# A change to a kernel

A Trainium2 kernel in raw Bass. Each change is traced through the code before it is run; then its result is given, and at the end why.

## The inputs

From the reference program:

~~~python
kernel_name = 'mk_metaformer_d1_conv_nhwc256_r4_10b186'
~~~

The reference program's inputs, by name, type and shape:

~~~text
x: float32 [32, 16, 16, 64]
L0_conv_w_q: float32 [1, 1, 64, 256]
L0_conv_w_k: float32 [1, 1, 64, 256]
L0_conv_w_v: float32 [1, 1, 64, 256]
L0_conv_w_local: float32 [3, 3, 256, 256]
L0_conv_b_local: float32 [256]
L0_conv_w_out: float32 [1, 1, 256, 64]
L0_conv_b_out: float32 [64]
L0_ffn_Wg: float32 [64, 8]
L0_ffn_bg: float32 [8]
L0_ffn_W1: float32 [8, 64, 256]
L0_ffn_b1: float32 [8, 256]
L0_ffn_W2: float32 [8, 256, 64]
L0_ffn_b2: float32 [8, 64]
~~~

## The kernel

This version passes the check below. Parts that the changes do not touch are left out, as marked.

~~~python
import numpy as np
import concourse.bass as bass
from concourse import mybir
from contextlib import ExitStack
F32 = mybir.dt.float32
F16 = mybir.dt.float16
U32 = mybir.dt.uint32
ACT = mybir.ActivationFunctionType
ALU = mybir.AluOpType
AX = mybir.AxisListType
B, HI, WI, C = 32, 16, 16, 64
HEADS, DK, WSZ = 8, 32, 8
HC = HEADS * DK
E, HID = 8, 256
P = 128
WT = WSZ * WSZ
NT = B * HI * WI // P
TG = 4
NG = NT // TG
GT = TG * P
IG = GT // (HI * WI)
PAIRS = HEADS // 2
EP = E // 2
TAPS = 9
PADW = WI + 2
CH = E * HID // P
EPS_C, EPS_T = 1e-6, 1e-5
SCALE = DK ** -0.5
XS = 16.0
WS = 16.0
def at(g, per, extra):
    i, off = g
    static = off * per + extra
    return static if i is None else i * (2 * per) + static
def sh(g, d):
    return (g[0], g[1] + d)
def real(g):
    return g[0] is not None or 0 <= g[1] < NG
def is_step(g, s):
    return g[0] is None and g[1] == s
def tile(g, u):
    return sh(g, u // TG), u % TG
def idx(g, per, extra=0):
    return at(g, per, extra)
def wait(eng, sem, value):
    if isinstance(value, int) and value <= 0:
        return
    eng.wait_ge(sem, value)
def steps(eng, body, first, last):
    for s in range(first, 4):
        body((None, s))
    with eng.Fori(2, NG // 2 - 1) as i:
        body((i, 0))
        body((i, 1))
    for s in range(NG - 2, last + 1):
        body((None, s))
def expert(c):
    return 2 * (c // 4) + c % 2, (c % 4) // 2
N2 = NT - 4 * TG
TP = (TAPS + 1) // 2
QT = NT // 4
GATE = 21
def program(nc, x, w_q, w_k, w_v, w_local, b_local, w_out, b_out, wg, bg, w1, b1, w2, b2, out):
    ctx = ExitStack()
    with ctx:
        def sb(name, shape, dt=F32):
            return ctx.enter_context(nc.sbuf_tensor(name, shape, dt))
        def sem(name):
            return ctx.enter_context(nc.semaphore(name))
        ident = sb("ident", [P, P])
# ... lines 71 to 76 left out
        wqT = sb("wqT", [DK, HEADS, 2, C])
        wkT = sb("wkT", [DK, HEADS, C])
        wvTh = sb("wvTh", [DK, HEADS, C])
        wvT = sb("wvT", [P, 2, C])
        wloc = sb("wloc", [P, 2, TAPS, HC])
        wo_sb = sb("wo_sb", [P, 2, C])
        wo_h = sb("wo_h", [DK, HEADS, C])
        vl = sb("vl", [P, TP, HC])
        vlT = sb("vlT", [P, TP, 2, P])
        rows = sb("rows", [23, P])
        cols = sb("cols", [P, 23])
        ybias = sb("ybias", [P, 1])
# ... lines 89 to 92 left out
        cv32 = sb("cv32", [C, TAPS * C])
        cv = sb("cv", [P, TAPS, 2, C], F16)
# ... lines 95 to 143 left out
        banks = [ctx.enter_context(nc.psum_tensor(f"bank{i}", [P, 512], F32)) for i in range(8)]
        wqkv_in = sem("wqkv_in")
        wout_in = sem("wout_in")
        wlocs = sem("wlocs")
        rows_in = sem("rows_in")
# ... lines 149 to 151 left out
        wT_done = sem("wT_done")
        qk_ready = sem("qk_ready")
        v_ready = sem("v_ready")
        g_done = sem("g_done")
        g_ready = sem("g_ready")
        wvo_done = sem("wvo_done")
        wvo_ready = sem("wvo_ready")
        vl_done = sem("vl_done")
        vl_ready = sem("vl_ready")
        cols_done = sem("cols_done")
        cols_ready = sem("cols_ready")
        vlT_done = sem("vlT_done")
        vlT_ready = sem("vlT_ready")
        cw_done = sem("cw_done")
        cw_ready = sem("cw_ready")
        ybias_ready = sem("ybias_ready")
        cv_ready = sem("cv_ready")
        cv_in = sem("cv_in")
        gatew_ready = sem("gatew_ready")
        dself = sem("dself")
# ... lines 172 to 225 left out
        out_tiles = out.rearrange("(t p) d -> p t d", p=P)
        dots = [banks[0], banks[1]]
        ptb, zb = banks[2], banks[3]
        attb = banks[4]
        BTA, BTB, X16, XT32, A0, A1, YT, A2, A3 = range(9)
        turn = [banks[5 + k % 3] for k in range(9)]
        a_turn = (A0, A1, A2, A3)
        hidb = [banks[i] for i in range(4)]
        outb = [banks[4], banks[5]]
        ring = [banks[6], banks[7]]
        vltb = [banks[0], banks[2], banks[3]]
        def w1_part(u):
            return slice(u * E * HID // 4, (u + 1) * E * HID // 4)
        def half(bank):
            return bank[:, 0:256].bitcast(F16)
        @block.sync
        def _(sp):
            sp.dma_start(wq_sb[:], w_q[0, 0]).then_inc(wqkv_in, 16)
            sp.dma_start(wk_sb[:], w_k[0, 0]).then_inc(wqkv_in, 16)
            sp.dma_start(wv_sb[:], w_v[0, 0]).then_inc(wqkv_in, 16)
            sp.dma_start(x_sb[:, 0:QT, :], x_tiles[:, 0:QT, :]).then_inc(xl[0], 16)
            for k in range(2):
                sp.dma_start(wloc[:, k], w_local.rearrange("a b i o -> i (a b) o")[k * P:(k + 1) * P]).then_inc(wlocs, 16)
            sp.dma_start(rows[0:16, :], b1.rearrange("e (k n) -> (e k) n", n=P)).then_inc(rows_in, 16)
            sp.dma_start(rows[16:20, :], b2.rearrange("(p e) n -> p (e n)", e=2)).then_inc(rows_in, 16)
            sp.dma_start(rows[20:22, :], b_local.rearrange("(k n) -> k n", n=P)).then_inc(rows_in, 16)
            for k in range(2):
                sp.dma_start(rows[22:23, k * C:(k + 1) * C], b_out.unsqueeze(0)).then_inc(rows_in, 16)
            for q in range(1, 4):
                sp.dma_start(x_sb[:, q * QT:(q + 1) * QT, :], x_tiles[:, q * QT:(q + 1) * QT, :]).then_inc(xl[q], 16)
            sp.dma_start(bg_sb[:], bg.unsqueeze(0).broadcast_to([P, E])).then_inc(ffnw, 16)
            for h in range(2):
                sp.dma_start(wg_sb[h * C:(h + 1) * C, :], wg).then_inc(ffnw, 16)
            for h in range(2):
                sp.dma_start(w1_sb[h * C:(h + 1) * C, :].rearrange("c (e n) -> c e n", e=E),
                             w1.rearrange("e c n -> c e n")).then_inc(ffnw, 16)
            sp.dma_start(w2_sb[:], w2.rearrange("e (k n) c -> n e k c", n=P)).then_inc(ffnw, 16)
            sp.wait_ge(cv_ready, 2)
            sp.dma_start(cv[C:P], cv[0:C]).then_inc(cv_in, 16)
            def body(g):
                prv = sh(g, -1)
                if real(prv):
                    b = prv[1] % 2
                    wait(sp, out_ready, at(prv, 1, 1))
                    sp.dma_start(out_tiles[:, bass.ds(idx(prv, TG), TG), :], ob[:, b]).then_inc(stored[b], 16)
            steps(sp, body, 0, NG)
            for b in range(2):
                sp.wait_ge(stored[b], 16 * (NG // 2))
        @block.gpsimd
        def _(pool):
            nc.gpsimd.memset(ident[:], 0.0).then_inc(pself, 1)
            nc.gpsimd.iota(iota8[:], [[1, E]], base=0, channel_multiplier=0,
                           allow_small_or_imprecise_dtypes=True).then_inc(idn, 1)
# ... lines 279 to 281 left out
            pool.wait_ge(idn, 2)
            nc.gpsimd.tensor_copy(ident16[:], ident[:]).then_inc(idn, 1)
            nc.gpsimd.memset(xsp[:], 0.0).then_inc(zeroed, 1)
            nc.gpsimd.memset(bd[:], 0.0).then_inc(zeroed, 1)
            def body(g):
                for u in range(TG):
                    t, v = tile(g, u)
                    if not real(t):
                        continue
                    wait(pool, rs_ready, at(t, TG, v + 1))
                    wait(pool, pt_done, at(t, TG, v - 1))
                    nc.gpsimd.tensor_tensor(pn[:, v % 2, :].rearrange("p (h j) -> p h j", h=HEADS), pe_[:, v % 2],
                                            rs[:, v % 2].unsqueeze(2).broadcast_to([P, HEADS, WT]),
                                            ALU.mult).then_inc(pn_ready, 1)
            steps(pool, body, 0, NG - 1)
            def experts(g):
                if not real(g):
                    return
                b = g[1] % 2
                wait(pool, f_done, at(g, 1, -1))
                wait(pool, yw_ready, at(g, EP, 2))
                nc.gpsimd.tensor_tensor(acc[:, b], yw[:, 0], yw[:, 1], ALU.add).then_inc(acc_ready, 1)
                for p in (2, 3):
                    wait(pool, yw_ready, at(g, EP, p + 1))
                    wait(pool, acc_ready, at(g, 3, p - 1))
                    nc.gpsimd.tensor_tensor(acc[:, b], acc[:, b], yw[:, p], ALU.add).then_inc(acc_ready, 1)
            steps(pool, experts, 0, NG - 1)
        @block.scalar
        def _(act):
            act.dma_start(wo_h[:], w_out[0, 0].rearrange("(h d) o -> d h o", d=DK)).then_inc(wout_in, 16)
            act.dma_start(wo_sb[:], w_out[0, 0].rearrange("(k i) o -> i k o", i=P)).then_inc(wout_in, 16)
            act.wait_ge(wT_done, 1)
            nc.scalar.copy(wkT[:], banks[1][0:DK, :].rearrange("p (h c) -> p h c", h=HEADS)).then_inc(qk_ready, 1)
            act.wait_ge(wT_done, 2)
            nc.scalar.copy(wvTh[:], banks[2][0:DK, :].rearrange("p (h c) -> p h c", h=HEADS)).then_inc(v_ready, 1)
            nc.scalar.copy(wvT[:], banks[3][:, 0:2 * C].rearrange("p (k c) -> p k c", k=2)).then_inc(v_ready, 1)
            act.wait_ge(sq_in, 1)
            nc.scalar.sqrt(vb[:, 0:QT], va[:, 0:QT]).then_inc(sq_done, 1)
            def gate_tanh(t):
                wait(act, gate_step, at(t, GATE, 7))
                nc.scalar.activation(th[:, t[1] % 2], gap[:, t[1] % 2], ACT.Tanh, scale=0.5).then_inc(tanh_ready, 1)
            def weights_out(t):
                wait(act, wt_done, at(t, 1, 1))
                wait(act, wb_done, at(t, EP, -EP))
                nc.scalar.copy(wdT[:, t[1] % 2], half(ring[1])[0:2 * E]).then_inc(wt_ready, 1)
            def spread_out(t, p):
                wait(act, wb_done, at(t, EP, p + 1))
                wait(act, yw_ready, at(t, EP, -EP))
                nc.scalar.copy(wb[:, t[1] % 2, p], ring[p % 2][:]).then_inc(wb_ready, 1)
            first = (None, 0)
            def body(g):
                nxt = sh(g, 1)
                if is_step(g, 0):
                    for j in range(2):
                        act.wait_ge(vl_done, j + 1)
                        nc.scalar.copy(vl[:, 2 * j:2 * j + 2], banks[2 + j][:].rearrange("p (m o) -> p m o", m=2)).then_inc(vl_ready, 1)
                    act.wait_ge(vl_done, 3)
                    nc.scalar.copy(vl[0:C, TP - 1], banks[4][0:C, 0:HC]).then_inc(vl_ready, 1)
                    for j in range(2):
                        act.wait_ge(vlT_done, j + 1)
                        nc.scalar.copy(vlT[:, 2 * j:2 * j + 2], vltb[j][:].rearrange("p (m a c) -> p m a c", m=2, a=2)).then_inc(vlT_ready, 1)
                    act.wait_ge(vlT_done, 3)
                    nc.scalar.copy(vlT[:, TP - 1, :, 0:C], vltb[2][:, 0:2 * C].rearrange("p (a c) -> p a c", a=2)).then_inc(vlT_ready, 1)
                    act.wait_ge(cw_done, 1)
                    nc.scalar.mul(cv32[:, 0:8 * C], banks[4][0:C, :], WS).then_inc(cw_ready, 1)
                    act.wait_ge(cw_done, 2)
                    nc.scalar.mul(cv32[:, 8 * C:], banks[3][0:C, 0:C], WS).then_inc(cw_ready, 1)
                for u in range(TG):
                    if real(nxt):
                        if u == 1:
                            wait(act, x16_done, at(nxt, 1, 1))
                            wait(act, conv_done, at(nxt, 1, -1))
                            if is_step(nxt, 0):
                                act.wait_ge(zeroed, 1)
                            b = nxt[1] % 2
                            src = half(turn[X16])
                            nc.scalar.copy(xsp[:, b, :, 1:1 + HI, 1:1 + WI],
                                           src.rearrange("p (m y c) -> p m y c", m=IG, y=HI)).then_inc(xsp_ready, 1)
                        if u in (2, 3):
                            for pr in (2 * (u - 2), 2 * (u - 2) + 1):
# ... lines 362 to 364 left out
                                dst = aa[:, nxt[1] % 2, pr, :].rearrange("p (n ty c) -> p ty n c", n=2, c=WSZ)
                                nc.scalar.mul(dst, src[:].rearrange("p (ty n c) -> p ty n c", n=2, c=WSZ),
                                              1.0 / WS).then_inc(a_ready, 1)
                    t, v = tile(g, u)
                    if real(t):
                        wait(act, sub_ready, at(t, TG, v + 1))
                        wait(act, pn_ready, at(t, TG, v - 1))
                        wait(act, sum_ready, at(t, TG, v - 1))
                        nc.scalar.activation(pe_[:, v % 2], sc[:, v % 2], ACT.Exp,
                                             scale=SCALE / XS / XS).then_inc(exp_ready, 1)
                    t, v = tile(g, u - 2)
                    if real(t):
                        wait(act, pt_done, at(t, TG, v + 1))
                        wait(act, z_done, at(t, TG, v - 1))
                        nc.scalar.copy(pt[:, v % 2], ptb[:].rearrange("p (a b) -> p a b", a=PAIRS)).then_inc(pt_ready, 1)
                    t, v = tile(g, u - 3)
                    if real(t):
                        wait(act, z_done, at(t, TG, v + 1))
                        wait(act, att_done, at(t, 1, -1))
                        nc.scalar.copy(zs[:, t[1] % 2, v], zb[:].rearrange("p (a b) -> p a b", a=PAIRS)).then_inc(z_ready, 1)
                    if is_step(g, NG) and u == 0:
                        gate_tanh(first)
                    if is_step(g, NG) and u == 2:
                        weights_out(first)
                    if is_step(g, 2) and u == 1:
                        act.wait_ge(sq_in, 2)
                        nc.scalar.sqrt(vb[:, QT:], va[:, QT:]).then_inc(sq_done, 1)
                    if is_step(g, NG - 2) and u == 1:
                        act.wait_ge(sq_in, 3)
                        nc.scalar.sqrt(vb[:, 0:N2], va[:, 0:N2]).then_inc(sq_done, 1)
                    if is_step(g, 3):
                        act.wait_ge(ffnw, 16 * 6)
                        nc.scalar.mul(w1_hi[:, w1_part(u)], w1_sb[:, w1_part(u)], WS).then_inc(w1_high, 1)
                    prv = sh(g, -1)
                    if u == TG - 1 and real(prv):
                        wait(act, att_done, at(prv, 1, 1))
                        wait(act, yt_done, at(prv, 1, -1))
                        nc.scalar.activation(ys[:, prv[1] % 2, :], attb[:], ACT.Identity, scale=1.0 / (XS * WS), bias=ybias[:, 0:1]).then_inc(y_ready, 1)
                    if is_step(g, NG) and u in (2, 3):
                        spread_out(first, 2 * (u - 2))
                        spread_out(first, 2 * (u - 2) + 1)
            steps(act, body, -1, NG)
            def experts(g):
# ... lines 408 to 411 left out
                for j in range(CH // 2):
                    if real(g):
                        for c in (2 * j, 2 * j + 1):
# ... lines 415 to 417 left out
                            nc.scalar.activation(hh[:, c % 4], hidb[c % 4][:], ACT.Gelu, scale=1.0 / (XS * WS),
                                                 bias=cols[:, 2 * e + k:2 * e + k + 1]).then_inc(gelu_ready, 1)
                    if j == 3 and real(nxt):
                        gate_tanh(nxt)
# ... lines 422 to 428 left out
        def _(dve):
            n = [0]
            def link(ins):
                n[0] += 1
                ins.then_inc(dself, 1)
                dve.wait_ge(dself, n[0])
            def variance(eps, lo, hi):
                me, qe, mo, qo = (st[:, lo:hi, k] for k in (1, 2, 4, 5))
                m, a, b_, v = (t[:, lo:hi] for t in (mean, va, vb, vc))
                link(nc.vector.tensor_tensor(m, me, mo, ALU.add))
                link(nc.vector.tensor_tensor(a, me, mo, ALU.subtract))
                link(nc.vector.tensor_tensor(b_, qe, qo, ALU.add))
                link(nc.vector.tensor_scalar(m, m, 0.5, None, ALU.mult))
                link(nc.vector.tensor_tensor(a, a, a, ALU.mult))
                link(nc.vector.tensor_scalar(b_, b_, 1.0 / C, eps, ALU.mult, ALU.add))
                link(nc.vector.scalar_tensor_tensor(v, a, 0.25, b_, ALU.mult, ALU.add))
                nc.vector.tensor_copy(a, v).then_inc(sq_in, 1)
            def rsqrt(count, lo, hi):
                r, a, b_, v = (t[:, lo:hi] for t in (rstd, va, vb, vc))
                dve.wait_ge(sq_done, count)
                link(nc.vector.reciprocal(r, b_))
                link(nc.vector.tensor_tensor(b_, r, r, ALU.mult))
                link(nc.vector.tensor_tensor(a, b_, v, ALU.mult))
                link(nc.vector.tensor_scalar(a, a, -0.5 * XS, 1.5 * XS, ALU.mult, ALU.add))
                link(nc.vector.tensor_tensor(r, r, a, ALU.mult))
            def statistics(lo, hi):
                dve.wait_ge(xl[lo // QT], 16)
                for v in range(lo, hi):
                    nc.vector.bn_stats(st[:, v, :], x_sb[:, v, :]).then_inc(st1_ready, 1)
            def split_g():
                dve.wait_ge(g_done, 1)
                link(nc.vector.tensor_scalar(g32[:], banks[4][:], WS, None, ALU.mult))
                link(nc.vector.tensor_copy(g_hi[:], g32[:]))
                nc.vector.tensor_tensor(g_lo[:], g32[:], g_hi[:], ALU.subtract).then_inc(g_ready, 1)
            dve.wait_ge(wT_done, 1)
            nc.vector.tensor_copy(wqT[:], banks[0][0:DK, :].rearrange("p (h c) -> p h c", h=HEADS)
                                  .unsqueeze(2).broadcast_to([DK, HEADS, 2, C])).then_inc(qk_ready, 1)
            statistics(0, QT)
            dve.wait_ge(st1_ready, QT)
            variance(EPS_C, 0, QT)
            rsqrt(1, 0, QT)
            def normalise(g, src, dup, hb):
                b = g[1] % 2
                for v in range(TG):
                    o = xn[:, b, v] if dup else xn[:, b, v, 0]
                    i = src[:, idx(g, TG, v), :]
                    if dup:
                        i = i.unsqueeze(1).broadcast_to([P, 2, C])
                    ins = nc.vector.tensor_scalar(o, i, mean[:, bass.ds(idx(g, TG, v), 1)],
                                                  rstd[:, bass.ds(idx(g, TG, v), 1)], ALU.subtract, ALU.mult)
# ... lines 479 to 482 left out
                nc.vector.tensor_tensor(hl[:, b, :, 1, :], xn[:, b, :, 0, :], hl[:, b, :, 0, :],
                                        ALU.subtract).then_inc(norm_ready, 1)
            def gate(t, residual_high=None):
                b = t[1] % 2
                done = [0]
                def step(ins):
                    done[0] += 1
                    ins.then_inc(gate_step, 1)
                def after():
                    wait(dve, gate_step, at(t, GATE, done[0]))
# ... lines 493 to 528 left out
            def second_xs(t):
                wait(dve, xt2_done, at(t, 1, 1))
                wait(dve, h_done, at(t, CH, -CH))
                nc.vector.tensor_copy(xs2[:, t[1] % 2], half(ring[0])).then_inc(xs2_ready, 1)
            first, second = (None, 0), (None, 1)
            def body(g):
                nxt, prv2, nn = sh(g, 1), sh(g, -2), sh(g, 2)
                if is_step(g, -1):
                    split_g()
                    dve.wait_ge(wvo_done, 1)
                    nc.vector.tensor_scalar(wvo[:], banks[0][:, 0:PAIRS * C].rearrange("p (a c) -> p a c", a=PAIRS),
                                            WS, None, ALU.mult).then_inc(wvo_ready, 1)
                if is_step(g, 0):
                    dve.wait_ge(cols_done, 1)
                    nc.vector.tensor_copy(cols[:], banks[1][:, 0:23]).then_inc(cols_ready, 1)
                    link(nc.vector.memset(ybias[:], 0.0))
                    dve.wait_ge(cw_done, 2)
                    dve.wait_ge(cols_ready, 1)
                    nc.vector.tensor_tensor(ybias[0:C, :], banks[1][0:C, 256:257], cols[0:C, 22:23], ALU.add).then_inc(ybias_ready, 1)
                    dve.wait_ge(cw_ready, 2)
                    cvt = cv32[:].rearrange("p (t c) -> p t c", t=TAPS)
                    nc.vector.tensor_copy(cv[0:C, :, 0, :], cvt).then_inc(cv_ready, 1)
                    dve.wait_ge(cv_ready, 1)
                    nc.vector.tensor_tensor(cv[0:C, :, 1, :], cvt, cv[0:C, :, 0, :], ALU.subtract).then_inc(cv_ready, 1)
                if is_step(g, 3):
                    dve.wait_ge(ffnw, 16 * 6)
                    link(nc.vector.tensor_scalar(wg_sb[:], wg_sb[:], WS, None, ALU.mult))
                    link(nc.vector.tensor_copy(wg_hl[:, 0], wg_sb[:]))
                    nc.vector.tensor_tensor(wg_hl[:, 1], wg_sb[:], wg_hl[:, 0], ALU.subtract).then_inc(gatew_ready, 1)
                    dve.wait_ge(idn, 3)
                    nc.vector.tensor_tensor(
                        sel[:].rearrange("k p (e c) -> k (p e) c", e=2),
                        ident[0:2 * E, 0:E].unsqueeze(2).broadcast_to([2 * E, E, C]),
                        ident[0:2 * E, E:2 * E].unsqueeze(2).broadcast_to([2 * E, E, C]), ALU.add).then_inc(gatew_ready, 1)
                for u in range(TG):
                    t, v = tile(g, u)
                    if real(t):
# ... lines 566 to 570 left out
                        nc.vector.tensor_tensor(sc[:, v % 2], src, mx[:, v % 2].unsqueeze(2).broadcast_to([P, HEADS, WT]),
                                                ALU.subtract).then_inc(sub_ready, 1)
                    t, v = tile(g, u - 1)
                    if real(t):
# ... lines 575 to 589 left out
                    if u == 2 and real(prv2):
# ... lines 591 to 594 left out
                        xd = x1[:, bass.ds(idx(prv2, TG), TG), :]
                        nc.vector.tensor_tensor(tmp[:, b], src[:, :, 0], xs, ALU.add).then_inc(x1_ready, 1)
                        wait(dve, x1_ready, at(prv2, 2, 1))
                        nc.vector.tensor_tensor(xd, src[:, :, 1], tmp[:, b], ALU.add).then_inc(x1_ready, 1)
                        wait(dve, x1_ready, at(prv2, 2, 2))
                        for v in range(TG):
                            ins = nc.vector.bn_stats(st[:, idx(prv2, TG, v), :], x1[:, idx(prv2, TG, v), :])
                        ins.then_inc(st_ready, 1)
                    if u == 0 and real(g):
                        for k in range(2):
                            wait(dve, bt_done, at(g, 2, k + 1))
                            wait(dve, z_done, at(g, TG, -TG))
                            nc.vector.tensor_copy(bt[:, g[1] % 2, k * TG:(k + 1) * TG],
                                                  turn[BTA + k][:].rearrange("p (a b) -> p a b", a=TG)).then_inc(bt_ready, 1)
                    if is_step(g, 3):
                        dve.wait_ge(w1_high, u + 1)
                        nc.vector.scalar_tensor_tensor(w1_lo[:, w1_part(u)], w1_sb[:, w1_part(u)], WS, w1_hi[:, w1_part(u)],
                                                       ALU.mult, ALU.subtract).then_inc(w1_ready, 1)
                    if is_step(g, 0) and u > 0:
                        statistics(QT + (u - 1) * QT // 2, QT + u * QT // 2)
                    if is_step(g, 1) and u < 3:
                        statistics(QT + (u + 3) * QT // 2, QT + (u + 4) * QT // 2)
                    if is_step(g, 2) and u == 0:
                        dve.wait_ge(st1_ready, NT)
                        variance(EPS_C, QT, NT)
                    if is_step(g, 2) and u == 2:
                        rsqrt(2, QT, NT)
                    if is_step(g, NG - 2) and u == 0:
                        dve.wait_ge(st_ready, N2 // TG)
# ... lines 624 to 639 left out
            def experts(g):
# ... lines 641 to 644 left out
                def pair_out(t, p):
                    wait(dve, ffn2_done, at(t, CH // 2, 2 * p + 2))
                    wait(dve, wb_ready, at(t, EP, p + 1))
                    wait(dve, acc_ready, at(t, 3, (-2, -2, -1, 0)[p]))
                    nc.vector.scalar_tensor_tensor(yw[:, p], outb[p % 2][:], cols[:, 16 + p:17 + p], wb[:, t[1] % 2, p],
                                                   ALU.add, ALU.mult).then_inc(yw_ready, 1)
                halves = ring[0][:].rearrange("p (t k c) -> p t k c", t=TG, k=2)
                def residual_high():
                    wait(dve, f_done, at(prv, 1, 1))
                    nc.vector.tensor_tensor(tmp[:, prv[1] % 2], halves[:, :, 0], x1[:, bass.ds(idx(prv, TG), TG), :],
                                            ALU.add).then_inc(o_step, 1)
                for j in range(CH // 2):
                    if j == 0:
# ... lines 658 to 665 left out
                    if j == 3:
# ... lines 667 to 670 left out
                        if real(prv):
                            b = prv[1] % 2
                            wait(dve, stored[b], at(sh(prv, -b), 8, 0))
                            wait(dve, o_step, at(prv, 1, 1))
                            nc.vector.tensor_tensor(ob[:, b], halves[:, :, 1], tmp[:, b], ALU.add).then_inc(out_ready, 1)
                    if j == 7 and real(nn):
                        wait(dve, xt2_done, at(nn, 1, -1))
# ... lines 678 to 680 left out
        def _(pe):
# ... lines 682 to 690 left out
            last.then_inc(wT_done, 1)
            pe.wait_ge(qk_ready, 2)
            for h in range(HEADS):
                last = nc.tensor.matmul(banks[4][:, h * C:(h + 1) * C], wqT[:, h].rearrange("p a c -> p (a c)"), wkT[:, h],
                                        start=True, stop=True)
            last.then_inc(g_done, 1)
            pe.wait_ge(v_ready, 2)
            pe.wait_ge(idn, 3)
            pe.wait_ge(wout_in, 32)
            for h in range(HEADS):
                o = (h % 2) * C
                last = nc.tensor.matmul(banks[0][o:o + C, (h // 2) * C:(h // 2 + 1) * C], wvTh[:, h], wo_h[:, h],
                                        start=True, stop=True)
            last.then_inc(wvo_done, 1)
            def conv_weights():
                pe.wait_ge(wlocs, 32)
                for j in range(2):
                    for hf in range(2):
                        for ic in range(2):
                            last = nc.tensor.matmul(banks[2 + j][hf * C:(hf + 1) * C, :], wvT[:, ic],
                                                    wloc[:, ic, 4 * j + hf:4 * j + hf + 3:2, :], start=(ic == 0), stop=(ic == 1))
                    last.then_inc(vl_done, 1)
                pe.wait_ge(g_ready, 1)
                for ic in range(2):
                    last = nc.tensor.matmul(banks[4][0:C, 0:HC], wvT[:, ic], wloc[:, ic, TAPS - 1], start=(ic == 0), stop=(ic == 1))
                last.then_inc(vl_done, 1)
                pe.wait_ge(rows_in, 16 * 5)
                nc.tensor.transpose(banks[1][:, 0:23], rows[:], ident[0:23, 0:23]).then_inc(cols_done, 1)
                pe.wait_ge(wvo_ready, 1)
                for m in range(TP):
                    pe.wait_ge(vl_ready, m // 2 + 1)
                    if m == 2:
                        pe.wait_ge(vl_ready, 3)
                    n = P if m < TP - 1 else C
                    for k in range(2):
                        o = (m % 2) * 2 * P + k * n
                        last = nc.tensor.transpose(vltb[m // 2][:, o:o + n], vl[0:n, m, k * P:(k + 1) * P], ident[0:n, 0:n])
                    if m % 2 == 1 or m == TP - 1:
                        last.then_inc(vlT_done, 1)
                pe.wait_ge(cols_ready, 1)
                for k in range(2):
                    nc.tensor.matmul(banks[1][0:C, 256:257], wo_sb[:, k], cols[:, 20 + k:21 + k], start=(k == 0), stop=(k == 1))
                for k in range(TAPS):
                    pe.wait_ge(vlT_ready, k // 4 + 1)
                    for oc in range(2):
                        last = nc.tensor.matmul(banks[4 if k < 8 else 3][0:C, (k % 8) * C:(k % 8 + 1) * C],
                                                vlT[:, k // 2, oc, (k % 2) * C:(k % 2 + 1) * C], wo_sb[:, oc],
                                                start=(oc == 0), stop=(oc == 1))
                    if k >= 7:
                        last.then_inc(cw_done, 1)
                pe.wait_ge(cw_ready, 2)
                pe.wait_ge(ybias_ready, 1)
            def do_a(nxt, pr):
                b = nxt[1] % 2
                bank = turn[a_turn[pr]]
                rhs = xsp[:, b, :, 1:1 + HI, 1:1 + WI]
                for hv, wsp in enumerate((g_hi, g_lo)):
                    last = nc.tensor.matmul(bank[:], wsp[:, pr * P:(pr + 1) * P], rhs, start=(hv == 0), stop=(hv == 1))
                last.then_inc(a_done, 1)
            def second_xt(t):
                wait(pe, norm_ready, at(t, 1, NG + 1))
                wait(pe, wb_ready, at(t, EP, -1))
                for k in range(TG):
                    last = nc.tensor.transpose(half(ring[0])[:, k * P:(k + 1) * P],
                                               hl[:, t[1] % 2, k].rearrange("p a c -> p (a c)"), ident16[:])
                last.then_inc(xt2_done, 1)
            def gate_logits(t):
                wait(pe, xs2_ready, at(t, 1, 1))
                wait(pe, wb_ready, at(t, EP, 0))
                for v in range(TG):
                    last = nc.tensor.matmul(ring[1][:, v * 2 * E:(v + 1) * 2 * E], xs2[:, t[1] % 2, v * P:(v + 1) * P],
                                            wg_hl[:].rearrange("p k e -> p (k e)"), start=True, stop=True)
                last.then_inc(gate_done, 1)
            def weights_t(t):
                wait(pe, gate_step, at(t, GATE, GATE))
                for k in range(TG):
                    last = nc.tensor.transpose(half(ring[1])[0:2 * E, k * P:(k + 1) * P],
                                               wdh[:, t[1] % 2, k].rearrange("p a e -> p (a e)"), ident16[:])
                last.then_inc(wt_done, 1)
            def spread(t, p):
                wait(pe, wt_ready, at(t, 1, 1))
                if p == 0:
                    wait(pe, out_ready, at(sh(t, -2), 1, 1))
                wait(pe, wb_ready, at(t, EP, p - 1))
                nc.tensor.matmul(ring[p % 2][:], sel[:, p], wdT[:, t[1] % 2], start=True, stop=True).then_inc(wb_done, 1)
            first = (None, 0)
            def body(g):
                nxt, prv, prv2 = sh(g, 1), sh(g, -1), sh(g, -2)
                if is_step(g, 0):
                    conv_weights()
                for u in range(TG):
                    t, v = tile(g, u)
                    if real(t):
                        b = t[1] % 2
                        if v == 0:
                            wait(pe, a_ready, at(t, PAIRS, PAIRS))
                            wait(pe, bd_ready, at(t, 2, 2))
                        wait(pe, sub_ready, at(t, TG, v - 1))
                        for pr in range(PAIRS):
                            for w in range(2):
                                last = nc.tensor.matmul(
                                    dots[v % 2][w * WT:(w + 1) * WT, pr * P:(pr + 1) * P],
                                    aa[:, b, pr, w * TG * WT + v * WT:w * TG * WT + (v + 1) * WT],
                                    bd[:, b, 2 * v + w].rearrange("p a j -> p (a j)"), start=True, stop=True)
                        last.then_inc(dots_done, 1)
# ... lines 796 to 828 left out
                    if u == 2:
                        if real(nxt):
                            if is_step(nxt, 0):
                                pe.wait_ge(g_ready, 1)
                            wait(pe, xsp_ready, at(nxt, 1, 1))
                            wait(pe, bt_ready, at(nxt, 2, 0))
# ... lines 835 to 854 left out
                    if u == 3:
# ... lines 856 to 860 left out
                        if real(prv):
                            wait(pe, z_ready, at(prv, TG, TG))
                            for k in range(2):
                                for hf in range(2):
                                    pr = 2 * hf + k
                                    last = nc.tensor.matmul(attb[hf * C:(hf + 1) * C, :], wvo[:, pr], zs[:, prv[1] % 2, :, pr, :],
                                                            start=False, stop=(k == 1), skip_group_check=True)
                            last.then_inc(att_done, 1)
                    t, v = tile(g, u - 2)
                    if real(t):
                        wait(pe, pn_ready, at(t, TG, v + 1))
                        wait(pe, pt_ready, at(t, TG, v))
                        for pr in range(PAIRS):
                            last = nc.tensor.transpose(ptb[:, pr * P:(pr + 1) * P], pn[:, v % 2, pr * P:(pr + 1) * P], ident[:])
                        last.then_inc(pt_done, 1)
                    t, v = tile(g, u - 3)
# ... lines 877 to 892 left out
                def ffn2(t, j):
                    for c in (2 * j, 2 * j + 1):
                        e, k = expert(c)
                        hf = (e % 2) * C
                        wait(pe, gelu_ready, at(t, CH, c + 1))
                        if k == 0 and c % 2 == 0:
                            wait(pe, yw_ready, at(t, EP, c // 4 - 1))
                        last = nc.tensor.matmul(outb[(c // 4) % 2][hf:hf + C, :], w2_sb[:, e, k], hh[:, c % 4],
                                                start=(k == 0), stop=(k == 1))
                    last.then_inc(ffn2_done, 1)
# ... lines 903 to 935 left out
_INS = ['x', 'L0_conv_w_q', 'L0_conv_w_k', 'L0_conv_w_v', 'L0_conv_w_local', 'L0_conv_b_local', 'L0_conv_w_out',
        'L0_conv_b_out', 'L0_ffn_Wg', 'L0_ffn_bg', 'L0_ffn_W1', 'L0_ffn_b1', 'L0_ffn_W2', 'L0_ffn_b2']
def kernel(**inputs):
# ... lines 939 to 942 left out
    for name in _INS:
# ... lines 944 to 947 left out
        args.append(nc.dram_tensor(f"in_{name}", a.shape, mybir.dt.from_np(a.dtype), kind="ExternalInput").ap())
    args.append(nc.dram_tensor("out", (B * HI * WI, C), F32, kind="ExternalOutput").ap())
# ... lines 950 to 953 left out
~~~

## The check

Each version is built for the chip and then run in the instruction-level simulator with its race detector on. The run must end, and the outputs must be finite and agree with the reference within bounds. A version can fail by a data race, a semaphore race, a deadlock, NaN or inf, wrong values, a read of memory that it has not written, or a refusal by the build. The simulator fills memory that was never written with NaN and refuses most reads of bytes that still belong to an earlier tile.

## Change 1, to the kernel above

~~~diff
--- before.py
+++ after.py
@@ -162,6 +162,7 @@
         cols_ready = sem("cols_ready")
         vlT_done = sem("vlT_done")
         vlT_ready = sem("vlT_ready")
+        ybias_done = sem("ybias_done")
         cw_done = sem("cw_done")
         cw_ready = sem("cw_ready")
         ybias_ready = sem("ybias_ready")
@@ -233,7 +234,8 @@
         hidb = [banks[i] for i in range(4)]
         outb = [banks[4], banks[5]]
         ring = [banks[6], banks[7]]
-        vltb = [banks[0], banks[2], banks[3]]
+        vlb = [banks[4], banks[3], banks[4]]
+        vltb = [banks[3], banks[4], banks[3]]
         def w1_part(u):
             return slice(u * E * HID // 4, (u + 1) * E * HID // 4)
         def half(bank):
@@ -244,13 +246,13 @@
             sp.dma_start(wk_sb[:], w_k[0, 0]).then_inc(wqkv_in, 16)
             sp.dma_start(wv_sb[:], w_v[0, 0]).then_inc(wqkv_in, 16)
             sp.dma_start(x_sb[:, 0:QT, :], x_tiles[:, 0:QT, :]).then_inc(xl[0], 16)
-            for k in range(2):
-                sp.dma_start(wloc[:, k], w_local.rearrange("a b i o -> i (a b) o")[k * P:(k + 1) * P]).then_inc(wlocs, 16)
             sp.dma_start(rows[0:16, :], b1.rearrange("e (k n) -> (e k) n", n=P)).then_inc(rows_in, 16)
             sp.dma_start(rows[16:20, :], b2.rearrange("(p e) n -> p (e n)", e=2)).then_inc(rows_in, 16)
             sp.dma_start(rows[20:22, :], b_local.rearrange("(k n) -> k n", n=P)).then_inc(rows_in, 16)
             for k in range(2):
                 sp.dma_start(rows[22:23, k * C:(k + 1) * C], b_out.unsqueeze(0)).then_inc(rows_in, 16)
+            for k in range(2):
+                sp.dma_start(wloc[:, k], w_local.rearrange("a b i o -> i (a b) o")[k * P:(k + 1) * P]).then_inc(wlocs, 16)
             for q in range(1, 4):
                 sp.dma_start(x_sb[:, q * QT:(q + 1) * QT, :], x_tiles[:, q * QT:(q + 1) * QT, :]).then_inc(xl[q], 16)
             sp.dma_start(bg_sb[:], bg.unsqueeze(0).broadcast_to([P, E])).then_inc(ffnw, 16)
@@ -311,7 +313,8 @@
             act.dma_start(wo_h[:], w_out[0, 0].rearrange("(h d) o -> d h o", d=DK)).then_inc(wout_in, 16)
             act.dma_start(wo_sb[:], w_out[0, 0].rearrange("(k i) o -> i k o", i=P)).then_inc(wout_in, 16)
             act.wait_ge(wT_done, 1)
-            nc.scalar.copy(wkT[:], banks[1][0:DK, :].rearrange("p (h c) -> p h c", h=HEADS)).then_inc(qk_ready, 1)
+            nc.scalar.copy(wqT[:], banks[0][0:DK, :].rearrange("p (h c) -> p h c", h=HEADS)
+                           .unsqueeze(2).broadcast_to([DK, HEADS, 2, C])).then_inc(qk_ready, 1)
             act.wait_ge(wT_done, 2)
             nc.scalar.copy(wvTh[:], banks[2][0:DK, :].rearrange("p (h c) -> p h c", h=HEADS)).then_inc(v_ready, 1)
             nc.scalar.copy(wvT[:], banks[3][:, 0:2 * C].rearrange("p (k c) -> p k c", k=2)).then_inc(v_ready, 1)
@@ -329,23 +332,28 @@
                 wait(act, yw_ready, at(t, EP, -EP))
                 nc.scalar.copy(wb[:, t[1] % 2, p], ring[p % 2][:]).then_inc(wb_ready, 1)
             first = (None, 0)
+            def conv_weights_out(u):
+                if u == 0:
+                    for j in range(2):
+                        act.wait_ge(vl_done, j + 1)
+                        nc.scalar.copy(vl[:, 2 * j:2 * j + 2], vlb[j][:].rearrange("p (m o) -> p m o", m=2)).then_inc(vl_ready, 1)
+                if u == 1:
+                    act.wait_ge(vl_done, 3)
+                    nc.scalar.copy(vl[0:C, TP - 1], vlb[2][0:C, 0:HC]).then_inc(vl_ready, 1)
+                for j in range(2):
+                    if u == j + 1:
+                        act.wait_ge(vlT_done, j + 1)
+                        nc.scalar.copy(vlT[:, 2 * j:2 * j + 2], vltb[j][:].rearrange("p (m a c) -> p m a c", m=2, a=2)).then_inc(vlT_ready, 1)
+                if u == 2:
+                    act.wait_ge(vlT_done, 3)
+                    nc.scalar.copy(vlT[:, TP - 1, :, 0:C], vltb[2][:, 0:2 * C].rearrange("p (a c) -> p a c", a=2)).then_inc(vlT_ready, 1)
+                if u == 3:
+                    act.wait_ge(cw_done, 1)
+                    nc.scalar.mul(cv32[:, 8 * C:], banks[3][0:C, 0:C], WS).then_inc(cw_ready, 1)
+                    act.wait_ge(cw_done, 2)
+                    nc.scalar.mul(cv32[:, 0:8 * C], banks[4][0:C, :], WS).then_inc(cw_ready, 1)
             def body(g):
                 nxt = sh(g, 1)
-                if is_step(g, 0):
-                    for j in range(2):
-                        act.wait_ge(vl_done, j + 1)
-                        nc.scalar.copy(vl[:, 2 * j:2 * j + 2], banks[2 + j][:].rearrange("p (m o) -> p m o", m=2)).then_inc(vl_ready, 1)
-                    act.wait_ge(vl_done, 3)
-                    nc.scalar.copy(vl[0:C, TP - 1], banks[4][0:C, 0:HC]).then_inc(vl_ready, 1)
-                    for j in range(2):
-                        act.wait_ge(vlT_done, j + 1)
-                        nc.scalar.copy(vlT[:, 2 * j:2 * j + 2], vltb[j][:].rearrange("p (m a c) -> p m a c", m=2, a=2)).then_inc(vlT_ready, 1)
-                    act.wait_ge(vlT_done, 3)
-                    nc.scalar.copy(vlT[:, TP - 1, :, 0:C], vltb[2][:, 0:2 * C].rearrange("p (a c) -> p a c", a=2)).then_inc(vlT_ready, 1)
-                    act.wait_ge(cw_done, 1)
-                    nc.scalar.mul(cv32[:, 0:8 * C], banks[4][0:C, :], WS).then_inc(cw_ready, 1)
-                    act.wait_ge(cw_done, 2)
-                    nc.scalar.mul(cv32[:, 8 * C:], banks[3][0:C, 0:C], WS).then_inc(cw_ready, 1)
                 for u in range(TG):
                     if real(nxt):
                         if u == 1:
@@ -372,6 +380,8 @@
                         wait(act, sum_ready, at(t, TG, v - 1))
                         nc.scalar.activation(pe_[:, v % 2], sc[:, v % 2], ACT.Exp,
                                              scale=SCALE / XS / XS).then_inc(exp_ready, 1)
+                    if is_step(g, 0):
+                        conv_weights_out(u)
                     t, v = tile(g, u - 2)
                     if real(t):
                         wait(act, pt_done, at(t, TG, v + 1))
@@ -461,8 +471,7 @@
                 link(nc.vector.tensor_copy(g_hi[:], g32[:]))
                 nc.vector.tensor_tensor(g_lo[:], g32[:], g_hi[:], ALU.subtract).then_inc(g_ready, 1)
             dve.wait_ge(wT_done, 1)
-            nc.vector.tensor_copy(wqT[:], banks[0][0:DK, :].rearrange("p (h c) -> p h c", h=HEADS)
-                                  .unsqueeze(2).broadcast_to([DK, HEADS, 2, C])).then_inc(qk_ready, 1)
+            nc.vector.tensor_copy(wkT[:], banks[1][0:DK, :].rearrange("p (h c) -> p h c", h=HEADS)).then_inc(qk_ready, 1)
             statistics(0, QT)
             dve.wait_ge(st1_ready, QT)
             variance(EPS_C, 0, QT)
@@ -538,18 +547,6 @@
                     dve.wait_ge(wvo_done, 1)
                     nc.vector.tensor_scalar(wvo[:], banks[0][:, 0:PAIRS * C].rearrange("p (a c) -> p a c", a=PAIRS),
                                             WS, None, ALU.mult).then_inc(wvo_ready, 1)
-                if is_step(g, 0):
-                    dve.wait_ge(cols_done, 1)
-                    nc.vector.tensor_copy(cols[:], banks[1][:, 0:23]).then_inc(cols_ready, 1)
-                    link(nc.vector.memset(ybias[:], 0.0))
-                    dve.wait_ge(cw_done, 2)
-                    dve.wait_ge(cols_ready, 1)
-                    nc.vector.tensor_tensor(ybias[0:C, :], banks[1][0:C, 256:257], cols[0:C, 22:23], ALU.add).then_inc(ybias_ready, 1)
-                    dve.wait_ge(cw_ready, 2)
-                    cvt = cv32[:].rearrange("p (t c) -> p t c", t=TAPS)
-                    nc.vector.tensor_copy(cv[0:C, :, 0, :], cvt).then_inc(cv_ready, 1)
-                    dve.wait_ge(cv_ready, 1)
-                    nc.vector.tensor_tensor(cv[0:C, :, 1, :], cvt, cv[0:C, :, 0, :], ALU.subtract).then_inc(cv_ready, 1)
                 if is_step(g, 3):
                     dve.wait_ge(ffnw, 16 * 6)
                     link(nc.vector.tensor_scalar(wg_sb[:], wg_sb[:], WS, None, ALU.mult))
@@ -606,14 +603,28 @@
                             wait(dve, z_done, at(g, TG, -TG))
                             nc.vector.tensor_copy(bt[:, g[1] % 2, k * TG:(k + 1) * TG],
                                                   turn[BTA + k][:].rearrange("p (a b) -> p a b", a=TG)).then_inc(bt_ready, 1)
+                    if is_step(g, -1) and u == 3:
+                        dve.wait_ge(cols_done, 1)
+                        nc.vector.tensor_copy(cols[:], banks[1][:, 0:23]).then_inc(cols_ready, 1)
+                    if is_step(g, 0) and u == 0:
+                        link(nc.vector.memset(ybias[:], 0.0))
+                        dve.wait_ge(ybias_done, 1)
+                        dve.wait_ge(cols_ready, 1)
+                        nc.vector.tensor_tensor(ybias[0:C, :], banks[1][0:C, 256:257], cols[0:C, 22:23], ALU.add).then_inc(ybias_ready, 1)
+                    if is_step(g, 1) and u == 0:
+                        dve.wait_ge(cw_ready, 2)
+                        cvt = cv32[:].rearrange("p (t c) -> p t c", t=TAPS)
+                        nc.vector.tensor_copy(cv[0:C, :, 0, :], cvt).then_inc(cv_ready, 1)
+                        dve.wait_ge(cv_ready, 1)
+                        nc.vector.tensor_tensor(cv[0:C, :, 1, :], cvt, cv[0:C, :, 0, :], ALU.subtract).then_inc(cv_ready, 1)
                     if is_step(g, 3):
                         dve.wait_ge(w1_high, u + 1)
                         nc.vector.scalar_tensor_tensor(w1_lo[:, w1_part(u)], w1_sb[:, w1_part(u)], WS, w1_hi[:, w1_part(u)],
                                                        ALU.mult, ALU.subtract).then_inc(w1_ready, 1)
                     if is_step(g, 0) and u > 0:
                         statistics(QT + (u - 1) * QT // 2, QT + u * QT // 2)
-                    if is_step(g, 1) and u < 3:
-                        statistics(QT + (u + 3) * QT // 2, QT + (u + 4) * QT // 2)
+                    if is_step(g, 1) and u > 0:
+                        statistics(QT + (u + 2) * QT // 2, QT + (u + 3) * QT // 2)
                     if is_step(g, 2) and u == 0:
                         dve.wait_ge(st1_ready, NT)
                         variance(EPS_C, QT, NT)
@@ -702,44 +713,41 @@
                 last = nc.tensor.matmul(banks[0][o:o + C, (h // 2) * C:(h // 2 + 1) * C], wvTh[:, h], wo_h[:, h],
                                         start=True, stop=True)
             last.then_inc(wvo_done, 1)
-            def conv_weights():
-                pe.wait_ge(wlocs, 32)
-                for j in range(2):
-                    for hf in range(2):
-                        for ic in range(2):
-                            last = nc.tensor.matmul(banks[2 + j][hf * C:(hf + 1) * C, :], wvT[:, ic],
-                                                    wloc[:, ic, 4 * j + hf:4 * j + hf + 3:2, :], start=(ic == 0), stop=(ic == 1))
+            def conv_weights(u):
+                if u == 0:
+                    pe.wait_ge(wlocs, 32)
+                    for j in range(2):
+                        for hf in range(2):
+                            for ic in range(2):
+                                last = nc.tensor.matmul(vlb[j][hf * C:(hf + 1) * C, :], wvT[:, ic],
+                                                        wloc[:, ic, 4 * j + hf:4 * j + hf + 3:2, :], start=(ic == 0), stop=(ic == 1))
+                        last.then_inc(vl_done, 1)
+                if u == 1:
+                    pe.wait_ge(vl_ready, 1)
+                    for ic in range(2):
+                        last = nc.tensor.matmul(vlb[2][0:C, 0:HC], wvT[:, ic], wloc[:, ic, TAPS - 1], start=(ic == 0), stop=(ic == 1))
                     last.then_inc(vl_done, 1)
-                pe.wait_ge(g_ready, 1)
-                for ic in range(2):
-                    last = nc.tensor.matmul(banks[4][0:C, 0:HC], wvT[:, ic], wloc[:, ic, TAPS - 1], start=(ic == 0), stop=(ic == 1))
-                last.then_inc(vl_done, 1)
-                pe.wait_ge(rows_in, 16 * 5)
-                nc.tensor.transpose(banks[1][:, 0:23], rows[:], ident[0:23, 0:23]).then_inc(cols_done, 1)
-                pe.wait_ge(wvo_ready, 1)
-                for m in range(TP):
-                    pe.wait_ge(vl_ready, m // 2 + 1)
-                    if m == 2:
-                        pe.wait_ge(vl_ready, 3)
-                    n = P if m < TP - 1 else C
-                    for k in range(2):
-                        o = (m % 2) * 2 * P + k * n
-                        last = nc.tensor.transpose(vltb[m // 2][:, o:o + n], vl[0:n, m, k * P:(k + 1) * P], ident[0:n, 0:n])
-                    if m % 2 == 1 or m == TP - 1:
+                for j in range(3):
+                    if (j == 0 and u == 1) or (j > 0 and u == 2):
+                        pe.wait_ge(vl_ready, min(j + 2, 3))
+                        if j == 2:
+                            pe.wait_ge(vlT_ready, 1)
+                        for m in range(2 * j, min(2 * j + 2, TP)):
+                            n = P if m < TP - 1 else C
+                            for k in range(2):
+                                o = (m % 2) * 2 * P + k * n
+                                last = nc.tensor.transpose(vltb[j][:, o:o + n], vl[0:n, m, k * P:(k + 1) * P], ident[0:n, 0:n])
                         last.then_inc(vlT_done, 1)
-                pe.wait_ge(cols_ready, 1)
-                for k in range(2):
-                    nc.tensor.matmul(banks[1][0:C, 256:257], wo_sb[:, k], cols[:, 20 + k:21 + k], start=(k == 0), stop=(k == 1))
-                for k in range(TAPS):
-                    pe.wait_ge(vlT_ready, k // 4 + 1)
-                    for oc in range(2):
-                        last = nc.tensor.matmul(banks[4 if k < 8 else 3][0:C, (k % 8) * C:(k % 8 + 1) * C],
-                                                vlT[:, k // 2, oc, (k % 2) * C:(k % 2 + 1) * C], wo_sb[:, oc],
-                                                start=(oc == 0), stop=(oc == 1))
-                    if k >= 7:
-                        last.then_inc(cw_done, 1)
-                pe.wait_ge(cw_ready, 2)
-                pe.wait_ge(ybias_ready, 1)
+                if u == 3:
+                    pe.wait_ge(vlT_ready, 3)
+                    for k in [TAPS - 1] + list(range(TAPS - 1)):
+                        for oc in range(2):
+                            last = nc.tensor.matmul(banks[4 if k < 8 else 3][0:C, (k % 8) * C:(k % 8 + 1) * C],
+                                                    vlT[:, k // 2, oc, (k % 2) * C:(k % 2 + 1) * C], wo_sb[:, oc],
+                                                    start=(oc == 0), stop=(oc == 1))
+                        if k >= 7:
+                            last.then_inc(cw_done, 1)
+                    pe.wait_ge(cw_ready, 1)
             def do_a(nxt, pr):
                 b = nxt[1] % 2
                 bank = turn[a_turn[pr]]
@@ -776,8 +784,6 @@
             first = (None, 0)
             def body(g):
                 nxt, prv, prv2 = sh(g, 1), sh(g, -1), sh(g, -2)
-                if is_step(g, 0):
-                    conv_weights()
                 for u in range(TG):
                     t, v = tile(g, u)
                     if real(t):
@@ -786,6 +792,8 @@
                             wait(pe, a_ready, at(t, PAIRS, PAIRS))
                             wait(pe, bd_ready, at(t, 2, 2))
                         wait(pe, sub_ready, at(t, TG, v - 1))
+                        if is_step(t, 0) and v == 1:
+                            pe.wait_ge(ybias_ready, 1)
                         for pr in range(PAIRS):
                             for w in range(2):
                                 last = nc.tensor.matmul(
@@ -866,6 +874,17 @@
                                     last = nc.tensor.matmul(attb[hf * C:(hf + 1) * C, :], wvo[:, pr], zs[:, prv[1] % 2, :, pr, :],
                                                             start=False, stop=(k == 1), skip_group_check=True)
                             last.then_inc(att_done, 1)
+                    if is_step(g, -1) and u == 3:
+                        pe.wait_ge(rows_in, 16 * 5)
+                        nc.tensor.transpose(banks[1][:, 0:23], rows[:], ident[0:23, 0:23]).then_inc(cols_done, 1)
+                    if is_step(g, 0):
+                        if u == 0:
+                            pe.wait_ge(cols_ready, 1)
+                            for k in range(2):
+                                last = nc.tensor.matmul(banks[1][0:C, 256:257], wo_sb[:, k], cols[:, 20 + k:21 + k],
+                                                        start=(k == 0), stop=(k == 1))
+                            last.then_inc(ybias_done, 1)
+                        conv_weights(u)
                     t, v = tile(g, u - 2)
                     if real(t):
                         wait(pe, pn_ready, at(t, TG, v + 1))
~~~

### Trace

1. Hunks in order.
- New semaphore `ybias_done`.
- `vlb` = banks 4, 3, 4 and `vltb` = banks 3, 4, 3 (before: 2, 3, 4 and 0, 2, 3).
- sync: the two `wloc` DMAs move behind the five `rows` DMAs.
- ACT now copies `wqT` from bank 0; DVE copies `wkT` from bank 1.
- The ACT evacuations become `conv_weights_out(u)`, called in step 0 after the Exp; bank 3 is now scaled before bank 4.
- DVE: the `cols`, `ybias` and `cv` work moves to step -1 u=3, step 0 u=0 and step 1 u=0.
- DVE statistics in step 1 shift from u<3 to u>0.
- PE: `conv_weights(u)` is split over u=0..3. The waits on `wvo_ready`, `cw_ready` 2, `g_ready` (inside it) and the old `ybias_ready` go; `ybias_ready` is now waited before dots tile 1. The `rows` transpose goes to step -1 u=3.

2. Prologue swap. PE waits `qk_ready` 2; the two increments are ACT's `wqT` and DVE's `wkT`, one each, both behind `wT_done` 1 as before. The ACT copy reads PSUM and writes SBUF with a partition dimension plus three free dimensions, legal there. Later writes to bank 0 (`wvo` matmuls) and bank 1 follow that same wait, so both reads are closed.

3. DMA order. `rows_in` is waited at 80 = 5 x 16 and `wlocs` at 32 = 2 x 16. Both are full totals, so no partial count can satisfy them, whatever order the DMAs complete in.

4. Bank 0 without `wvo_ready`. Can dots tile 0 overwrite bank 0 while DVE reads it for `wvo`? PE waits `bd_ready` 2 before that tile. In the printed pool code `bd` is only memset. Printed ACT has no place for it except three lines inside the `a` loop. The remaining writer is DVE's body at step -1, whose own lines are left out. The `wvo` read stands at the head of that body, before the `u` loop, and the Trainium skill gives VectorE a strict FIFO. A later DVE increment therefore follows the `wvo` read. On the printed lines this closes, by inference about `bd`.

5. Bank 1. Step -1 u=3: the transpose writes columns 0:23 and raises `cols_done`; DVE copies and raises `cols_ready`. Step 0 u=0: PE waits `cols_ready` 1, writes column 256 and raises `ybias_done`; DVE waits it and reads. Dots tile 1 is the next writer of bank 1, in u=1, and it now has `pe.wait_ge(ybias_ready, 1)`. The memset of `ybias` is linked before the add. ACT's first use of `ybias` follows `att_done`, from PE instructions behind that wait.

6. Banks 3 and 4, by hand.
- u=0: PE writes bank 4 (`vl_done` 1), then bank 3 (`vl_done` 2). Bank 4 was read by `split_g`; PE waited `g_ready` 1 at step -1 u=2. Bank 3 was read for `wvT`; PE waited `v_ready` 2. ACT gives `vl_ready` 1 for bank 4 and 2 for bank 3.
- u=1: PE waits `vl_ready` 1 and writes bank 4 (`vl_done` 3). Then j=0 waits min(2,3)=2 and writes bank 3 (`vlT_done` 1). ACT gives `vl_ready` 3, then `vlT_ready` 1.
- u=2: j=1 waits `vl_ready` 3 and writes bank 4 while ACT may read bank 3. j=2 waits `vlT_ready` 1 and writes bank 3, m=4 only. ACT gives `vlT_ready` 2 and 3.
- u=3: PE waits `vlT_ready` 3. No write meets a read of the same bank.

7. Count of `cw_done`. The order is k=8, then 0..7. Tap 8 passes `k >= 7` and gives 1; tap 7 gives 2. ACT reads bank 3 at 1 and bank 4 at 2, matching. Each output group is finished by its oc=1 matmul before the next group's start clears bits, so no partial sum is lost.

8. Next users. `zb` is bank 3; z for tile 0 comes in u=3 after `pe.wait_ge(cw_ready, 1)`, which is ACT's read of bank 3. `ptb` is bank 2, no longer used by the weights, and its old reader was closed by `v_ready` 2.

9. Bank 4 after the removed `cw_ready` 2. `attb` is next written by the group 0 convolution, in left-out lines. ACT waits `conv_done` at(nxt,1,-1) in u=1: at step 1 that is 1. ACT reads `attb` for a group at the end of the following step. Both place that convolution early in step 1. It consumes `cv[C:P]`, filled by the DMA behind `cv_ready` 2, which follows `cw_ready` 2. A `cv_in` wait there would cover bank 4; the line itself is not printed.

10. Deadlock in step 0? ACT u=0: Exp needs `sub_ready` 1, from DVE after dots 0, which PE issues before `conv_weights(0)`. PE u=1 needs `ybias_ready`, from DVE u=0, fed by PE u=0. PE conv(1) needs `vl_ready` 2 from ACT u=0. ACT u=1 needs `vl_done` 3 from PE u=1. PE conv(2) needs ACT u=1 only. ACT `pt` in u=2 comes after its conv part, and PE's tile 0 transposes come after conv(2) in the same order. PE u=3 holds on `cw_ready` 1; ACT reaches it after Exp tile 3, which needs dots tile 3, issued at the head of PE u=3, and `pn_ready` 2. Pool's tile 1 waits `rs_ready` 2 and `pt_done` at(t,4,0)=0. The chain ends. ACT also needs `a_done` for group 1; part of PE's u=3 block is left out, but its visible section precedes conv(3).

11. Deadlock in step 1? DVE writes `cv` in u=0 behind `sc`, the tile (0,3) work and the `bt` copies. PE's dots for (1,0) stand at the top of u=0. If the convolution stood before the `bt` transposes in the left-out lines, PE would wait for `cv` while DVE waits for `bt_done`. Their order is not printed and no visible line shows that cycle. This stays the residual risk.

12. `cv` itself: DVE waits `cw_ready` 2, writes the high part, waits `cv_ready` 1, subtracts; sync waits 2. Both halves of `cv` are written before the DMA copies them.

13. Statistics with QT=16: step 0 covers 16..40. Step 1, u=1,2,3, covers 40..48, 48..56, 56..64. The total is 64 increments, and step 2 waits `st1_ready` 64. The xl indices are 1, 1, 2, 2, 3, 3, each group within its loaded quarter.

14. Weighing. Counts, banks and statistics ranges agree throughout. The riskiest new access is the z write into bank 3 in step 0, closed by `pe.wait_ge(cw_ready, 1)` with tap 8 issued first. The dots writes rest on `bd_ready` and `ybias_ready`. The unseen order of convolution and `bt` leaves a small chance of a hang; the forecast is that the version passes.

Verdict before the run: it passes the check (chance of passing: 85 in 100).

### Result

The version passed the check.

## Why change 1 passed

A near version deadlocked:

~~~text
DeadlockException: Deadlock detected!
simulate(): machine quiescent with 10 timeline(s) still parked — deadlock:
  Core 0: ACT waits for PE, PE waits for ACT.
  The program has branches, so an instruction said to be still to come may never run.
  Core 0: ACT is stuck at I-412 (TensorCopy, kernel.py:387): pt_done (Sem153) is 1 and must be >= 2. PE I-3519 (Matmult, kernel.py:893) would add 1, but comes 4 instructions after I-3515, where PE is stuck; 30 more instructions would add to it.
[cut]
~~~

From that version to this one:

~~~diff
--- before.py
+++ after.py
@@ -381,4 +381,6 @@
                         nc.scalar.activation(pe_[:, v % 2], sc[:, v % 2], ACT.Exp,
                                              scale=SCALE / XS / XS).then_inc(exp_ready, 1)
+                    if is_step(g, 0):
+                        conv_weights_out(u)
                     t, v = tile(g, u - 2)
                     if real(t):
@@ -395,6 +397,4 @@
                     if is_step(g, NG) and u == 2:
                         weights_out(first)
-                    if is_step(g, 0):
-                        conv_weights_out(u)
                     if is_step(g, 2) and u == 1:
                         act.wait_ge(sq_in, 2)
~~~

Step 0, u=3 is where the new interleaving can most easily lock. PE runs `conv_weights(3)`, which ends in `pe.wait_ge(cw_ready, 1)`, and only then issues the `ptb` transposes of tile 1 that raise `pt_done` to 2. The `cw_ready` increments come from ACT's `conv_weights_out(3)`. Here that call stands directly after the Exp, before `wait(act, pt_done, at(t, TG, v + 1))`. ACT can therefore scale bank 3, release PE, receive the transposes and then copy `pt`.

The near version called `conv_weights_out(u)` after the `pt` and `zs` copies. At u=3, v=1, ACT waits for `pt_done` 2. The message shows exactly that: value 1, need 2, at I-412, with PE held at I-3515, four instructions before I-3519, which would add the increment. The message does not name PE's semaphore; it is likely `cw_ready`, whose first increment was then behind ACT's own `pt_done` wait. At u=2 that order still worked, since PE's `conv_weights(2)` needs only what ACT gave by u=1. The deciding rule comes from the code: where two engines wait in program order, neither may hold an increment behind a wait that itself depends on that increment. The run is a simulator pass; a chip run is not run.

The trace in hindsight. Step 10 decided it: it placed ACT's conversion before the `pt` copy and PE's `conv_weights` before the transposes. It spells this out for u=2; at u=3 it follows `cw_ready` but leaves the `pt_done` 2 wait unnamed, and that is where the near version locked. 

Recounted: `pn_ready` 2 for Exp tile 3, statistics 16 to 40 and 40 to 64, `conv_done` 1 at step 1, `cw_done` 1 at tap 8 and 2 at tap 7.

Steps 4, 8, 9 and 11 rested on left-out lines: the writer of `bd`, the z writes, the `cv_in` wait, and the order of convolution and `bt` transposes. The pass settles the hang doubt of step 11 and shows no race in the simulator; it does not reveal those lines.

To carry over. When a setup block is split and interleaved into a pipelined step on two engines, compare, for each slot u, the order of the new waits with the existing handovers on both queues. One matching slot (u=2) does not clear the next (u=3).
